# A change to a kernel

A Trainium2 kernel in raw Bass for eight cores. Each change is traced through the code before it is run; then its result is given, and at the end why.

## The inputs

From the reference program:

~~~python
kernel_name = 'mk_seq_postln_d1_jaxref_2048_0b6d9c'
~~~

The reference program's inputs, by name, type and shape, before any split over the cores:

~~~text
L0_attn_x: float32 [4, 2048, 2048]
L0_attn_w_q: float32 [2048, 2048]
L0_attn_w_k: float32 [2048, 2048]
L0_attn_w_v: float32 [2048, 2048]
L0_attn_w_o: float32 [2048, 2048]
L0_attn_gate: float32 [1]
L0_attn_memories: float32 [4, 2048, 2048]
L0_attn_memory_norms: float32 [4, 2048]
L0_ffn_w_up: float32 [4096, 2048]
L0_ffn_w_down: float32 [2048, 4096]
~~~

## The kernel

This version passes the check below. Parts that the changes do not touch are left out, as marked.

~~~python
import math
import numpy as np
import ml_dtypes
from contextlib import ExitStack
import concourse.bass as bass
import concourse.mybir as mybir
from concourse.bass_utils import run_bass_kernel_spmd
F32 = mybir.dt.float32
BF16 = mybir.dt.bfloat16
F8 = mybir.dt.float8e4
ALU = mybir.AluOpType
AX = mybir.AxisListType
AF = mybir.ActivationFunctionType
BF = ml_dtypes.bfloat16
D = 2048
S = 2048
M4 = 4
DI = 4096
NCK = 16
NCI = 32
OWN = 1024
CH = 512
# ... lines 23 to 27 left out
NB8 = 8
QUNITS = ([(oc, 0) for oc in range(4)] + [(oc, 1) for oc in range(4)]
          + [(oc, lc) for oc in range(4, NCK) for lc in (0, 1)]
          + [(oc, lc) for oc in range(NCK) for lc in (2, 3)])
# ... lines 32 to 52 stand in the diff
    xB = dt("xB", [4 * 128, NCK * CH], F32, kind="ExternalInput")
    x_own = dt("x_own", [OWN, D], F32, kind="ExternalInput")
    wqB = dt("wqB", [NCK * 128, NCK * 128], F32, kind="ExternalInput")
# ... lines 56 to 62 stand in the diff
    gate = dt("gate", [1, 1], F32, kind="ExternalInput")
    maskc = dt("maskc", [128, 256], BF16, kind="ExternalInput")
    identb = dt("identb", [128, 128], BF16, kind="ExternalInput")
    ident4 = dt("ident4", [4, 4], F32, kind="ExternalInput")
    onesrf = dt("onesrf", [1, 128], F32, kind="ExternalInput")
    onescf = dt("onescf", [128, 1], F32, kind="ExternalInput")
    out = dt("out", [OWN, D], F32, kind="ExternalOutput")
    wup8 = dt("wup8", [8 * 128, NCK * CH], F8, kind="Internal")
    wdn8 = dt("wdn8", [4 * 128, NCI * CH], F8, kind="Internal")
    x2d = dt("x2d", [OWN, D], F32, kind="Internal")
    sigd = dt("sigd", [NCK * 128, OWN], BF16, kind="Internal")
    root = ExitStack()
    with root:
        def sem(name):
            return root.enter_context(nc.semaphore(name))
        base = (int(nc.sbuf_base) + 31) // 32 * 32
        def tile(name, parts, cols, dtype, at):
            return nc.alloc_sbuf_tensor_at(name, [parts, cols], dtype, offset=base + at)
        idb = tile("idb", 128, 128, BF16, 212544)
        onerf = tile("onerf", 1, 128, F32, 212000)
        onecf = tile("onecf", 128, 1, F32, 211968)
        gb = tile("gb", 128, 2, F32, 211680)
        wtilb = tile("wtilb", 128, M4, F32, 211648)
        coefb = tile("coefb", 128, 8 * M4, F32, 211520)
# ... lines 87 to 94 left out
        lsT = tile("lsT", 128, NCK * OWN, BF16, 98304)
# ... lines 96 to 106 left out
        rawT = tile("rawT", 4, OWN, F32, 204800)
        kw = tile("kw", 128, NCK * 256, BF16, 131072)
        vw = tile("vw", 128, NCK * 256, BF16, 139264)
        kT = [tile("kT0", 128, 2 * S, BF16, 147456), tile("kT1", 128, 2 * S, BF16, 65536)]
        vv = [tile("vv0", 128, 16 * 256, BF16, 155648), tile("vv1", 128, 16 * 256, BF16, 73728)]
# ... lines 112 to 123 stand in the diff
        yb = [tile("yb0", 128, D, F32, 180224), tile("yb1", 128, D, F32, 188416)]
        mag = tile("mag", 128, D, F32, 196608)
        xq = tile("xq", 128, D, BF16, 204800)
        xqT = tile("xqT", 128, 8 * D, BF16, 65536)
        wup = [tile("wup%d" % j, 128, NCK * CH, F8, 131072 + 8192 * j if j < 6 else 98304 + 8192 * (j - 6))
               for j in range(8)]
        wdn = [tile("wdn%d" % u, 128, NCI * CH, F8, at) for u, at in enumerate((65536, 81920, 114688, 98304))]
        rA, rB, rC = (tile("r%d" % i, 128, DI, BF16, at) for i, at in enumerate((57344, 180224, 188416)))
# ... lines 132 to 145 left out
        ps_all = root.enter_context(nc.psum_tensor("ps_all", [128, 4096], F32))
        ps = [ps_all[:, i * 512:(i + 1) * 512] for i in range(8)]
        psb_all = ps_all.bitcast(BF16)
        psb = [psb_all[:, i * 1024:(i + 1) * 1024] for i in range(8)]
        v_own, s_own = sem("v_own"), sem("s_own")
        owned = {"v": 0, "s": 0}
        def vset(ins):
            owned["v"] += 1
            ins.then_inc(v_own, 1)
            nc.vector.wait_ge(v_own, owned["v"])
# ... lines 156 to 158 left out
            nc.scalar.wait_ge(s_own, owned["s"])
        const_in, mn_in = sem("const_in"), sem("mn_in")
        x0_in = [sem("x0_in%d" % i) for i in range(4)]
        x_in = [sem("x_in%d" % i) for i in range(4)]
# ... lines 163 to 169 stand in the diff
        s_mm, mx_v, p_s, n_v, tb_mm, pt_ev = (
            sem(n) for n in ("s_mm", "mx_v", "p_s", "n_v", "tb_mm", "pt_ev"))
        ac_mm, ac_ev = sem("ac_mm"), sem("ac_ev")
        g_sig, g_mm, g_v, sw_red = (sem(n) for n in ("g_sig", "g_mm", "g_v", "sw_red"))
# ... lines 174 to 180 stand in the diff
        th_v = sem("th_v")
        wo_in = [sem("wo_in%d" % i) for i in range(4)]
        wu_in = [sem("wu_in%d" % i) for i in range(8)]
        wd_in = [sem("wd_in%d" % i) for i in range(4)]
        x2_in = [sem("x2_in%d" % i) for i in range(4)]
        xr_in, x2_st = [sem("xr_in0"), sem("xr_in1")], [sem("x2_st0"), sem("x2_st1")]
        out_st = [sem("out_st%d" % i) for i in range(4)]
        cell_mm, cell_ev = sem("cell_mm"), sem("cell_ev")
        l1a_v, l1_s, l1b_v, x2_s, l1c_v, mag_s, xq_v = (
            sem(n) for n in ("l1a_v", "l1_s", "l1b_v", "x2_s", "l1c_v", "mag_s", "xq_v"))
        tr_mm, tr_ev = sem("tr_mm"), sem("tr_ev")
        s2_v, sq_s, rq_v = (sem(n) for n in ("s2_v", "sq_s", "rq_v"))
        l2a_v, l2_s, l2b_v, ob_s = (sem(n) for n in ("l2a_v", "l2_s", "l2b_v", "ob_s"))
        WO, UP, DN = 0, 32, 96
        def bank_of(c):
            return 2 + c % 6
        def piece(i):
            if i < 32:
                j, c = divmod(i, 4)
# ... lines 200 to 207 stand in the diff
            area = (0, 1) if j >= 4 else (step % 2,)
            areas.append(area)
            before.append(max(last_in[a] for a in area))
            for a in area:
# ... lines 212 to 219 left out
        for step in range(NSTEP):
# ... lines 221 to 225 left out
        def pool_program(g):
            def chunk(lc):
                for dq in range(4):
                    g.dma_start(xTb[:, lc * 8192 + dq * 2048: lc * 8192 + (dq + 1) * 2048],
                                xB.ap()[lc * 128:(lc + 1) * 128, dq * 2048:(dq + 1) * 2048]
                                ).then_inc(x_in[lc] if lc else x0_in[dq], 16)
            def query_weights(oc):
                g.dma_start(wq[oc][:], wqB.ap()[oc * 128:(oc + 1) * 128, :]).then_inc(wq_in[oc], 16)
# ... lines 234 to 237 left out
            g.dma_start(mntb[:], mnB.ap()).then_inc(mn_in, 16)
# ... lines 239 to 243 left out
            for p in range(NPAIR):
                if p:
                    g.wait_ge(ac_mm, CELL["k", p - 1, 7] + 1)
                else:
                    g.wait_ge(q_mm, 32 + 4)
                g.dma_start(kw[:], wkB.ap()[p * 128:(p + 1) * 128, :]).then_inc(k_in, 16)
                if p:
                    g.wait_ge(ac_mm, CELL["v", p - 1, 15] + 1)
# ... lines 252 to 288 stand in the diff
                g.dma_start(x2d.ap()[b * 128:(b + 1) * 128, :], yb[b % 2][:]).then_inc(x2_st[b % 2], 16)
            for b in range(6):
                keep(b)
                g.wait_ge(x2_st[b % 2], 16 * (b // 2 + 1))
                g.wait_ge(mag_s, b + 1)
                g.dma_start(yb[b % 2][:], x_own.ap()[(b + 2) * 128:(b + 3) * 128, :]).then_inc(xr_in[b % 2], 16)
            keep(6)
            g.wait_ge(cell_mm, UP)
# ... lines 297 to 299 left out
            g.wait_ge(cell_mm, UP + 32)
            g.dma_start(wdn[0][:], wdn8.ap()[0:128, :]).then_inc(wd_in[0], 16)
            g.dma_start(wdn[2][:], wdn8.ap()[256:384, :]).then_inc(wd_in[2], 16)
            g.wait_ge(cell_mm, UP + 48)
            g.dma_start(wdn[1][:, 0:8192], wdn8.ap()[128:256, 0:8192]).then_inc(wd_in[1], 16)
            g.wait_ge(cell_mm, DN)
# ... lines 306 to 314 left out
        def sync_program(sy):
            for dst, given in ((idb, identb), (onerf, onesrf), (onecf, onescf), (id4, ident4),
                               (maskb, maskc), (mntf, mnB)):
                sy.dma_start(dst[:], given.ap()).then_inc(const_in, 16)
            sy.dma_start(gb[0:1, 0:1], gate.ap()).then_inc(const_in, 16)
            for n in range(32):
                oc, lc = QUNITS[n]
                sy.wait_ge(q_ev, n + 1)
                sy.dma_start(sigd.ap()[oc * 128:(oc + 1) * 128, lc * CH:(lc + 1) * CH], sig[n % 3][:]
                             ).then_inc(sig_st[n % 3], 16)
            for i in range(128):
                buf = i % 4
                if i >= 4:
                    sy.wait_ge(sw_red, i - 3)
                if i < 64:
                    rb, chb = divmod(i, 8)
                    part = wupB.ap()[rb * 128:(rb + 1) * 128, chb * 1024:(chb + 1) * 1024]
                else:
                    rb, chb = divmod(i - 64, 16)
                    part = wdnB.ap()[rb * 128:(rb + 1) * 128, chb * 1024:(chb + 1) * 1024]
                sy.dma_start(swst[buf][:], part).then_inc(sw_in[buf], 16)
# ... lines 336 to 347 stand in the diff
                if i + 2 < NP:
                    fetch(i + 2)
            for ss in range(8):
                sy.wait_ge(ob_s, ss + 1)
                sy.dma_start(out.ap()[ss * 128:(ss + 1) * 128, :], yd[ss % 4][:]).then_inc(out_st[ss % 4], 16)
# ... lines 353 to 361 stand in the diff
            for n, (oc, lc) in enumerate(QUNITS):
                t.wait_ge(wq_in[oc], 16)
                if n >= 4:
# ... lines 365 to 367 left out
                for dc in range(NCK):
                    if n == 0 and dc % 4 == 0:
                        t.wait_ge(x0_in[dc // 4], 16)
                    mm = t.matmul(ps[n % 4][:, 0:CH], wq[oc][:, dc * 128:(dc + 1) * 128],
                                  xTb[:, lc * 8192 + dc * CH: lc * 8192 + (dc + 1) * CH],
                                  start=(dc == 0), stop=(dc == NCK - 1))
                mm.then_inc(q_mm, 1)
                if 2 <= n < 34:
                    raw(n - 2)
            def free_cell(cell):
                i = CELL[cell]
                if i >= 2:
                    t.wait_ge(ac_ev, i - 1)
                return ps[4 + i % 2]
            def keys(p, n):
                hip, st = divmod(n, 4)
                t.wait_ge(k_in, 16 * (p + 1))
                dst = free_cell(("k", p, n))
                for dc in range(NCK):
                    mm = t.matmul(dst[:, 0:CH], kw[:, dc * 256 + hip * 128: dc * 256 + hip * 128 + 128],
                                  xTb[:, st * 8192 + dc * CH: st * 8192 + (dc + 1) * CH],
                                  start=(dc == 0), stop=(dc == NCK - 1))
                mm.then_inc(ac_mm, 1)
            def values(p, kb):
                t.wait_ge(v_in, 16 * (p + 1))
                dst = free_cell(("v", p, kb))
                c0 = (kb // 4) * 8192 + (kb % 4) * 128
                for dc in range(NCK):
                    mm = t.matmul(dst[:, 0:256], xTb[:, c0 + dc * CH: c0 + dc * CH + 128],
                                  vw[:, dc * 256:(dc + 1) * 256], start=(dc == 0), stop=(dc == NCK - 1))
                mm.then_inc(ac_mm, 1)
            for n in range(8):
                keys(0, n)
                if n == 1:
                    t.wait_ge(q_ev, NQ)
                    t.wait_ge(g_sig, 1)
                    t.matmul(ps[2][:, 0:1], onerf[:, :], rr[0:1, 15:16], start=True, stop=True).then_inc(g_mm, 1)
                    t.wait_ge(sg_all, 1)
                    for oc in range(NCK):
                        mm = t.matmul(ps[0][0:1, 0:M4], sbarF[:, oc:oc + 1], mntf[:, oc * M4:(oc + 1) * M4],
                                      start=(oc == 0), stop=(oc == NCK - 1))
                    mm.then_inc(rel_mm, 1)
                if n == 4:
                    t.wait_ge(wt_v, 1)
                    t.matmul(ps[1][:, 0:M4], onerf[:, :], rr[0:1, 9:13], start=True, stop=True).then_inc(wt_mm, 1)
                    t.wait_ge(raw_v, 2)
                    for ss in range(8):
# ... lines 415 to 429 stand in the diff
                k0 = (h % 2) * S
                qq = qT[:, h * OWN + j * 128: h * OWN + (j + 1) * 128]
                for w in range(2):
                    for c0 in range(0, n, CH):
                        c1 = min(n, c0 + CH)
                        t.matmul(dst[:, w, c0:c1], qq, kT[p % 2][:, k0 + w * OWN + c0: k0 + w * OWN + c1],
                                 start=True, stop=(c1 < n))
                for w in range(2):
                    mm = t.matmul(dst[:, w, n - 128:n], idb[:], maskb[:, w * 128:(w + 1) * 128],
                                  start=False, stop=True)
                mm.then_inc(s_mm, 1)
            def weights_turned(step):
                n = 128 * (step % 8 + 1)
                t.wait_ge(n_v, step + 1)
                for b, s0, s1 in pieces_of[step]:
                    if b >= 2:
                        t.wait_ge(pt_ev, b - 1)
                    for s_ in range(s0, s1):
                        c0 = (s_ % 2) * n + (s_ // 2) * 128
                        mm = t.transpose(psb[6 + b % 2][:, (s_ - s0) * 128:(s_ - s0 + 1) * 128],
                                         pp[step % 3][:, c0:c0 + 128], idb[:])
                    mm.then_inc(tb_mm, 1)
            def outputs(i):
                h, two = divmod(i, 4)
# ... lines 454 to 459 stand in the diff
                    kb = (s_ % 2) * 8 + s_ // 2
                    c0 = 0 if s_ < blocks - 2 else 128
                    mm = t.matmul(dst[:, c0:256], vv[p % 2][:, kb * 256 + (h % 2) * 128: kb * 256 + (h % 2) * 128 + 128],
                                  pt[i % 2][:, s_ * 256 + c0:(s_ + 1) * 256],
# ... lines 464 to 478 stand in the diff
                    outputs((step - 3) // 2)
                if step == SUM_STEP:
                    t.wait_ge(swred_v, 1)
                    dst = free_cell(("w", step, 0))
                    t.matmul(dst[0:1, 0:1], pm[:, 0:1], onecf[:, 0:1], start=True, stop=True)
                    t.matmul(dst[0:1, 1:2], pm[:, 1:2], onecf[:, 0:1], start=True, stop=True).then_inc(ac_mm, 1)
                if step == THR_STEP:
# ... lines 486 to 528 stand in the diff
                    i = 2 * ss + h2
                    if i >= 2:
                        t.wait_ge(tr_ev, i - 1)
                    for j in range(8):
                        dc = h2 * 8 + j
# ... lines 534 to 550 stand in the diff
                n = 4 * ss + k
                t.wait_ge(rq_v, n + 1)
                t.wait_ge(tr_ev, 16 + n - 1)
                for j in range(8):
                    mm = t.transpose(psb[n % 2][:, j * 128:(j + 1) * 128],
                                     rq[n % 2][:, j * 128:(j + 1) * 128], idb[:])
                mm.then_inc(tr_mm, 1)
            for ss in range(8):
                t.wait_ge(tr_ev, 2 * ss + 2)
                for j in range(8):
                    c = UP + 8 * ss + j
                    dst = cell_bank(c)
                    if ss == 0:
                        t.wait_ge(wu_in[j], 16)
                    for dc in range(NCK):
                        mm = t.matmul(dst, xqT[:, ss * D + dc * 128: ss * D + (dc + 1) * 128],
                                      wup[j][:, dc * CH:(dc + 1) * CH],
                                      start=(dc == 0), stop=(dc == NCK - 1))
                    mm.then_inc(cell_mm, 1)
# ... lines 570 to 573 left out
            for ss in range(8):
                t.wait_ge(tr_ev, 16 + 4 * (ss + 1))
                for u in range(4):
                    c = DN + 4 * ss + u
                    dst = cell_bank(c)
                    if ss == 0:
                        t.wait_ge(wd_in[u], 32 if u == 1 else 16)
                    for ic in range(NCI):
                        mm = t.matmul(dst, rqT[ss][:, ic * 128:(ic + 1) * 128],
                                      wdn[u][:, ic * CH:(ic + 1) * CH],
                                      start=(ic == 0), stop=(ic == NCI - 1))
                    mm.then_inc(cell_mm, 1)
# ... lines 586 to 588 left out
        def scalar_program(s):
            s.wait_ge(const_in, 112)
            s.activation(rr[0:1, 15:16], gb[0:1, 0:1], AF.Sigmoid).then_inc(g_sig, 1)
            for n in range(NQ):
# ... lines 593 to 595 left out
                s.activation(qneg[n % 2][:], ps[n % 4][:, 0:CH], AF.Relu, scale=-1.0).then_inc(q_relu, 1)
                s.wait_ge(q_relu, n + 1)
                s.activation(qexp[n % 2][:], qneg[n % 2][:], AF.Exp, scale=-1.0).then_inc(q_exp, 1)
            def taken(cell):
                kind, p, n = cell
                i = CELL[cell]
                bank = ps[4 + i % 2]
# ... lines 603 to 608 stand in the diff
                    h, two = divmod(p, 4)
                    dst, given = lsT[:, h * OWN + two * 256: h * OWN + (two + 1) * 256], bank[:, 0:256]
                if kind == "w":
                    dst, given = (swr[0:1, 0:2], bank[0:1, 0:2]) if p == SUM_STEP else (sw4[:, 0:4], bank[:, 0:4])
                s.wait_ge(ac_mm, i + 1)
                s.activation(dst, given, AF.Copy).then_inc(ac_ev, 1)
            def weights_taken(step):
                i, half = divmod(step, 2)
                for b, s0, s1 in pieces_of[step]:
                    s.wait_ge(tb_mm, b + 1)
                    if i >= 2:
                        s.wait_ge(ac_mm, CELL["o", i - 2, 0] + 1)
                    dst = pt[i % 2][:, s0 * 256:s1 * 256].rearrange("p (c w) -> p c w", w=256)
                    s.activation(dst[:, :, half * 128:(half + 1) * 128],
                                 psb[6 + b % 2][:, 0:(s1 - s0) * 128].rearrange("p (c w) -> p c w", w=128), AF.Copy
                                 ).then_inc(pt_ev, 1)
            def rel_weights():
                s.wait_ge(rel_v, 1)
                s.activation(rr[0:1, 9:13], rr[0:1, 5:9], AF.Exp).then_inc(rel_exp, 1)
            for n in range(8):
# ... lines 629 to 647 stand in the diff
                    if step >= 3:
                        s.wait_ge(tb_mm, piece_end[step - 3])
# ... lines 650 to 670 stand in the diff
                    s.wait_ge(tr_mm, i + 1)
                    s.activation(xqT[:, ss * D + h2 * 1024: ss * D + (h2 + 1) * 1024],
                                 psb[i % 2][:, 0:1024], AF.Copy).then_inc(tr_ev, 1)
            s.wait_ge(th_v, NP)
            for b in range(8):
                y = yb[b % 2][:]
# ... lines 677 to 679 left out
                s.activation(y, y, AF.Identity, bias=nb1[:, b:b + 1], scale=rs1[:, b:b + 1]).then_inc(x2_s, 1)
# ... lines 681 to 685 left out
                s.activation(mag[:], y, AF.Identity, bias=magc[:, 0:1], scale=qs1[:, b:b + 1]).then_inc(mag_s, 1)
# ... lines 687 to 692 left out
            for ss in range(8):
                s.wait_ge(s2_v, ss + 1)
                for k in range(4):
# ... lines 696 to 698 left out
                    s.activation(sq[n % 2][:], rbuf[ss][:, k * 1024:(k + 1) * 1024], AF.Square,
                                 scale=s2c[:, ss:ss + 1]).then_inc(sq_s, 1)
# ... lines 701 to 704 left out
            for b in range(8):
# ... lines 706 to 709 left out
                s.activation(y, y, AF.Identity, bias=nb2[:, b:b + 1], scale=rs2[:, b:b + 1]).then_inc(ob_s, 1)
        def vector_program(v):
            def magnitude(i):
                buf = i % 4
                v.wait_ge(sw_in[buf], 16 * (i // 4 + 1))
                v.reduce_sum(swpart[:, i:i + 1], swst[buf][:], AX.X, apply_absolute_value=True
                             ).then_inc(sw_red, 1)
            mags = 0
            for n, (oc, lc) in enumerate(QUNITS):
                if lc < 2:
                    v.wait_ge(q_relu, n + 1)
                    v.tensor_single_scalar(qT[:, oc * OWN + lc * CH: oc * OWN + (lc + 1) * CH],
                                           ps[n % 4][:, 0:CH], ATT_SCALE, ALU.mult).then_inc(q_cp, 1)
                v.wait_ge(q_exp, n + 1)
                if n >= 3:
                    v.wait_ge(q_ev, n - 2)
                    v.wait_ge(raw_mm, min(32, n - 2))
                    v.wait_ge(sig_st[n % 3], 16 * len(range(n % 3, min(n, 32), 3)))
                v.scalar_tensor_tensor(sig[n % 3][:], ps[n % 4][:, 0:CH], 0.0, qexp[n % 2][:], ALU.max, ALU.add,
                                       accum_out=sbar[:, oc * 4 + lc: oc * 4 + lc + 1]).then_inc(q_ev, 1)
                if n == 34:
                    v.wait_ge(raw_mm, 32)
# ... lines 732 to 738 stand in the diff
            vset(v.tensor_reduce(sbarF[:], sbar[:].rearrange("p (c l) -> p c l", l=4), AX.X, ALU.add))
            v.nop().then_inc(sg_all, 1)
            v.wait_ge(g_mm, 1)
            vset(v.tensor_copy(gb[:, 0:1], ps[2][:, 0:1]))
            v.tensor_scalar(gb[:, 1:2], gb[:, 0:1], -1.0, 1.0, ALU.mult, ALU.add).then_inc(g_v, 1)
            v.wait_ge(rel_mm, 1)
            vset(v.tensor_single_scalar(rr[0:1, 0:M4], ps[0][0:1, 0:M4], 1.0 / S, ALU.mult))
            vset(v.reduce_max(rr[0:1, 4:5], rr[0:1, 0:M4], AX.X))
            v.tensor_single_scalar(rr[0:1, 5:9], rr[0:1, 0:M4], rr[0:1, 4:5], ALU.subtract).then_inc(rel_v, 1)
# ... lines 748 to 750 left out
            v.tensor_single_scalar(rr[0:1, 9:13], rr[0:1, 9:13], rr[0:1, 14:15], ALU.mult).then_inc(wt_v, 1)
# ... lines 752 to 756 left out
            for ss in range(8):
                v.tensor_mul(coefb[:, ss * M4:(ss + 1) * M4], coefb[:, ss * M4:(ss + 1) * M4], wtilb[:]
                             ).then_inc(coef_v, 1)
# ... lines 760 to 763 left out
            def divided(step):
# ... lines 765 to 768 left out
                v.tensor_scalar(pp[step % 3][:, 0:2 * n], pp[step % 3][:, 0:2 * n], rden[:, c:c + 1], gb[:, 1:2],
                                ALU.mult, ALU.mult).then_inc(n_v, 1)
            def mean_parts():
                v.wait_ge(sw_red, 128)
                vset(v.reduce_sum(pm[:, 0:1], swpart[:, 0:64], AX.X))
                v.reduce_sum(pm[:, 1:2], swpart[:, 64:128], AX.X).then_inc(swred_v, 1)
            def thresholds():
                v.wait_ge(ac_ev, CELL["w", SUM_STEP, 0] + 1)
                vset(v.tensor_scalar(swr[0:1, 2:4], swr[0:1, 0:2], 1.0 / (D * DI), Q_EPS, ALU.mult, ALU.max))
                v.tensor_single_scalar(swr[0:1, 4:6], swr[0:1, 2:4], 0.5, ALU.mult).then_inc(swsc_v, 1)
# ... lines 779 to 793 stand in the diff
                c = step % 4
                v.wait_ge(s_mm, step + 1)
# ... lines 796 to 802 stand in the diff
                    mean_parts()
                if step == SUM_STEP + 1:
                    thresholds()
                if step == PIECE_STEP - 1:
                    v.wait_ge(ac_ev, CELL["w", THR_STEP, 0] + 1)
                if step >= PIECE_STEP and halves < 2 * NA:
# ... lines 809 to 845 stand in the diff
                if ht == 0:
                    v.wait_ge(xr_in[ss % 2], 16 * (ss // 2 + 1))
                v.wait_ge(cell_mm, c + 1)
                v.tensor_tensor(y, ps[bank_of(c)], y, ALU.add).then_inc(cell_ev, 1)
                v.wait_ge(cell_ev, c + 1)
                s0 = (ss % 2) * 24 + ht * 6
                vset(v.bn_stats(st1[:, s0:s0 + 6], y))
# ... lines 853 to 856 left out
            def ln1_scale(b):
                v.wait_ge(l1_s, b + 1)
                vset(v.reciprocal(rs1[:, b:b + 1], sd1[:, b:b + 1]))
                v.tensor_scalar(nb1[:, b:b + 1], mv1[:, 2 * b:2 * b + 1], -1.0, rs1[:, b:b + 1],
                                ALU.mult, ALU.mult).then_inc(l1b_v, 1)
            def x_scale(b):
# ... lines 863 to 866 left out
                v.tensor_single_scalar(qs1[:, b:b + 1], qs1[:, b:b + 1], 127.0, ALU.mult).then_inc(l1c_v, 1)
# ... lines 868 to 944 left out
        o_st = sem("o_st")
# ... lines 946 to 958 left out
    return np.concatenate([tri, other], axis=1).astype(BF)
# ... lines 960 to 970 left out
def _blocked(w, width):
    rows, cols = w.shape
    b = w.reshape(rows // 128, 128, cols // width, width).transpose(2, 1, 0, 3)
    return np.ascontiguousarray(b.reshape(cols // width * 128, rows // 128 * width))
def kernel(**inputs):
    cst = _consts()
    f32 = lambda name: np.asarray(inputs[name], dtype=np.float32)
    f32c = lambda a: np.ascontiguousarray(np.asarray(a, dtype=np.float32))
    shared = {
        "wqB": _blocked(f32("L0_attn_w_q").T, 128),
        "wkB": _blocked(f32("L0_attn_w_k").T, 256),
        "wvB": _blocked(f32("L0_attn_w_v").T, 256),
        "woB": _blocked(f32("L0_attn_w_o").T, CH),
        "wupB": _blocked(f32("L0_ffn_w_up").T, CH),
# ... lines 985 to 992 stand in the diff
    in_maps = []
    for core in range(8):
        h = core % 2
        own, other = own_rows(h), own_rows(1 - h)
        xb = xall[core // 2]
        in_maps.append({
            **shared, "xB": _blocked(xb[np.concatenate([own, other])].T, CH), "x_own": f32c(xb[own]),
# ... lines 1000 to 1003 left out
    for core in range(8):
        outp[core // 2, own_rows(core % 2)] = np.asarray(res.results[core]["out"])
    return outp
~~~

## The check

Each version is built for the chip and then run in the instruction-level simulator with its race detector on. The run must end, and the outputs must be finite and agree with the reference within bounds. A version can fail by a data race, a semaphore race, a deadlock, NaN or inf, wrong values, a read of memory that it has not written, or a refusal by the build. The simulator fills memory that was never written with NaN and refuses most reads of bytes that still belong to an earlier tile. The race detector takes semaphore waits and drains, with what follows from them, as order. Queue order serves between TensorE's matmuls and transposes, except in the row-tile case below; on another engine it does not order a compute instruction's write after an earlier compute instruction's read, whatever the distance. It also counts as data races, when nothing orders them, two engines on one PSUM bank and 32-partition quadrant, reads included; two matmuls from different row tiles of one tiling mode into one bank and quadrant; and two Pool instructions in which different Q7 cores both read or both write the same 16 partitions, the cores being counted from each operand's start partition. A wait on an engine's compute instruction covers its earlier compute instructions. Most reads of SBUF or PSUM bytes last written under another tensor's name are refused, padding included.

## Change 1, to the kernel above

~~~diff
--- before.py
+++ after.py
@@ -32,21 +32,25 @@
 NQ = len(QUNITS)
 NPAIR = 8
 NSTEP = 16 * NPAIR
-MAG_Q, MAG_KV = 32, 20
-SUM_STEP, THR_STEP, PIECE_STEP = 41, 43, 46
+MAG_Q, MAG_KV = 48, 14
+SUM_STEP, THR_STEP, PIECE_STEP, LAST_PAIR = 45, 47, 50, 112
+FIRST_MEM = {123: [0], 124: [1], 125: [2], 126: [3], 127: [4], 128: [5], 129: [6, 7]}
+def beside(step):
+    p, t = divmod(step, 16)
+    if step >= NSTEP or (t >= 8 and p == NPAIR - 1):
+        return [("m", 0, ss) for ss in FIRST_MEM.get(step, [])]
+    return [("v", p, t), ("v", p, 8 + t)] if t < 8 else [("k", p + 1, t - 8)]
 def cell_order():
-    cells = [("k", 0, n) for n in range(8)] + [("v", 0, n) for n in range(16)]
+    cells = [("k", 0, n) for n in range(8)]
     for step in range(NSTEP + 2):
-        p, t = divmod(step, 16)
-        if p < NPAIR - 1:
-            cells += [("k", p + 1, t)] if t < 8 else [("v", p + 1, 2 * t - 16), ("v", p + 1, 2 * t - 15)]
+        cells += beside(step)
         if step % 2 and step >= 3:
             cells.append(("o", (step - 3) // 2, 0))
         if step in (SUM_STEP, THR_STEP):
             cells.append(("w", step, 0))
     return {c: i for i, c in enumerate(cells)}
 CELL = cell_order()
-NA, NP = 40, 64
+NA, NP = 30, 64
 def build_program():
     nc = bass.Bass("TRN2", target_bir_lowering=False)
     dt = nc.dram_tensor
@@ -56,7 +60,7 @@
     wkB = dt("wkB", [8 * 128, NCK * 256], F32, kind="ExternalInput")
     wvB = dt("wvB", [8 * 128, NCK * 256], F32, kind="ExternalInput")
     woB = dt("woB", [4 * 128, NCK * CH], F32, kind="ExternalInput")
-    memB = dt("memB", [32 * 128, NCK * 256], F32, kind="ExternalInput")
+    memB = dt("memB", [16 * 128, NCK * CH], F32, kind="ExternalInput")
     mnB = dt("mnB", [128, NCK * M4], F32, kind="ExternalInput")
     wupB = dt("wupB", [8 * 128, NCK * CH], F32, kind="ExternalInput")
     wdnB = dt("wdnB", [4 * 128, NCI * CH], F32, kind="ExternalInput")
@@ -112,12 +116,12 @@
         pt = [tile("pt0", 128, 16 * 256, BF16, 81920), tile("pt1", 128, 16 * 256, BF16, 90112)]
         pp = [tile("pp%d" % i, 128, S, BF16, 163840 + 4096 * i) for i in range(3)]
         sigT = tile("sigT", 128, NCK * OWN, BF16, 131072)
-        scrB1 = tile("scrB1", 128, 1024, F32, 163840)
-        scrB2 = tile("scrB2", 128, 1024, F32, 172032)
-        membuf = [tile("membuf0", 128, M4 * NCK * 256, BF16, 0),
-                  tile("membuf1", 128, M4 * NCK * 256, BF16, 32768)]
-        mtok = [tile("mtok0", 128, 8 * 256, BF16, 65536), tile("mtok1", 128, 8 * 256, BF16, 69632)]
-        wst = [tile("wst0", 128, 2048, F32, 188416), tile("wst1", 128, 2048, F32, 196608)]
+        ring = (0, 16384, 32768, 188416)
+        memt = [tile("mem%d" % i, 128, NCK * CH, BF16, at) for i, at in enumerate(ring)]
+        acc = [tile("acc0", 128, 8 * CH, F32, 49152), tile("acc1", 128, 8 * CH, F32, 81920)]
+        mtok = tile("mtok", 128, 8 * CH, BF16, 65536)
+        wstA = [tile("wstA0", 128, 2048, F32, 188416), tile("wstA1", 128, 2048, F32, 196608)]
+        wstM = [tile("wstM0", 128, 2048, F32, 163840), tile("wstM1", 128, 2048, F32, 73728)]
         tnb = tile("tnb", 128, 2048, BF16, 176128)
         tout = [tile("tout0", 128, 2048, F8, 180224), tile("tout1", 128, 2048, F8, 182272)]
         wos = [tile("wos%d" % i, 128, NCK * CH, BF16, 16384 * i) for i in range(4)]
@@ -163,7 +167,7 @@
         wq_in = [sem("wq_in%d" % i) for i in range(NCK)]
         k_in, v_in, sig_in = sem("k_in"), sem("v_in"), sem("sig_in")
         sw_in = [sem("sw_in%d" % i) for i in range(4)]
-        mem_in = [sem("mem_in0"), sem("mem_in1")]
+        mem_in = [sem("mem_in%d" % i) for i in range(4)]
         q_mm, q_cp, q_ev, q_relu, q_exp, raw_mm, raw_v = (
             sem(n) for n in ("q_mm", "q_cp", "q_ev", "q_relu", "q_exp", "raw_mm", "raw_v"))
         sig_st = [sem("sig_st%d" % i) for i in range(3)]
@@ -174,7 +178,7 @@
         sg_all = sem("sg_all")
         rel_mm, rel_v, rel_exp, wt_v, wt_mm = (sem(n) for n in ("rel_mm", "rel_v", "rel_exp", "wt_v", "wt_mm"))
         rawt_mm, coef_v = sem("rawt_mm"), sem("coef_v")
-        m_mm, m_s, m_v = (sem(n) for n in ("m_mm", "m_s", "m_v"))
+        m_mm, m_ev = sem("m_mm"), sem("m_ev")
         swred_v, swsc_v = sem("swred_v"), sem("swsc_v")
         t_mm, t_ev = sem("t_mm"), sem("t_ev")
         wt_in, wt_st = [sem("wt_in0"), sem("wt_in1")], [sem("wt_st0"), sem("wt_st1")]
@@ -200,8 +204,12 @@
                 return wup8, wupB, j, c * 2048
             u, c = divmod(i - 32, 8)
             return wdn8, wdnB, u, c * 2048
-        def pieces_m(n):
-            return NA + max(0, min(NP - NA, (NP - NA) * (n - 2) // 50))
+        def pieces_m(i):
+            return NA + max(0, min(NP - NA, (NP - NA) * (i - 4) // 96))
+        def mem_slot(k):
+            return k % 4 if k else 3
+        def mem_full(k):
+            return 16 * 4 * len([i for i in range(k + 1) if mem_slot(i) == mem_slot(k)])
         areas, last_in, before = [], {0: -1, 1: -1}, []
         for step in range(NSTEP):
             j = step % 8
@@ -252,37 +260,49 @@
                 else:
                     g.wait_ge(q_mm, 32 + 8)
                 g.dma_start(vw[:], wvB.ap()[p * 128:(p + 1) * 128, :]).then_inc(v_in, 16)
+            def memory(k):
+                for dq in range(4):
+                    g.dma_start(memt[mem_slot(k)][:, dq * 2048:(dq + 1) * 2048],
+                                memB.ap()[k * 128:(k + 1) * 128, dq * 2048:(dq + 1) * 2048]
+                                ).then_inc(mem_in[mem_slot(k)], 16)
+            def sigma(dcs):
+                for dc in dcs:
+                    g.dma_start(sigT[:, dc * OWN:(dc + 1) * OWN], sigd.ap()[dc * 128:(dc + 1) * 128, :]
+                                ).then_inc(sig_in, 16)
+            g.wait_ge(th_v, NA)
+            memory(0)
+            for i in range(3):
+                g.wait_ge(sig_st[i], 16 * len(range(i, 32, 3)))
+            g.wait_ge(ac_mm, CELL["k", 7, 7] + 1)
+            sigma(range(0, 4))
+            g.wait_ge(s_mm, LAST_PAIR)
+            sigma(range(8, 12))
+            g.wait_ge(ac_mm, CELL["o", 55, 0] + 1)
+            sigma(range(12, 16))
             g.wait_ge(ac_mm, CELL["v", 7, 15] + 1)
-            for et in range(8):
-                buf = et % 2
-                if et >= 2:
-                    g.wait_ge(m_mm, 8 * (et - 1))
-                for m in range(M4):
-                    i = et * M4 + m
-                    g.dma_start(membuf[buf][:, m * 4096:(m + 1) * 4096], memB.ap()[i * 128:(i + 1) * 128, :]
-                                ).then_inc(mem_in[buf], 16)
-                if et == 0:
-                    g.wait_ge(ac_mm, CELL["o", 55, 0] + 1)
-                    for i in range(3):
-                        g.wait_ge(sig_st[i], 16 * len(range(i, 32, 3)))
-                    for oc in range(NCK):
-                        g.dma_start(sigT[:, oc * OWN:(oc + 1) * OWN], sigd.ap()[oc * 128:(oc + 1) * 128, :]
-                                    ).then_inc(sig_in, 16)
+            sigma(range(4, 8))
+            for k in range(1, 16):
+                if k == 3:
+                    g.wait_ge(ac_mm, CELL["m", 0, 7] + 1)
+                elif k >= 5:
+                    g.wait_ge(m_mm, 8 * (k - 4))
+                memory(k)
             for ht in range(4):
-                g.wait_ge(m_mm, 56 if ht < 2 else 64)
+                g.wait_ge(m_mm, (8 * 12, 8 * 13, 8 * 14, 8 * 14)[ht])
+                if ht == 3:
+                    g.wait_ge(m_ev, 24)
                 for dq in range(4):
                     g.dma_start(wos[ht][:, dq * 2048:(dq + 1) * 2048],
                                 woB.ap()[ht * 128:(ht + 1) * 128, dq * 2048:(dq + 1) * 2048]
                                 ).then_inc(wo_in[ht], 16)
-                if ht == 1:
-                    g.wait_ge(th_v, NP)
-                    g.wait_ge(wt_st[0], 16 * (NP // 2))
-                    g.wait_ge(wt_st[1], 16 * (NP // 2))
-                    for b in range(2):
-                        g.dma_start(yb[b][:], x_own.ap()[b * 128:(b + 1) * 128, :]).then_inc(xr_in[b], 16)
+            g.wait_ge(th_v, NP)
+            g.wait_ge(wt_st[0], 16 * (NP // 2))
+            g.wait_ge(wt_st[1], 16 * (NP // 2))
+            for b in range(2):
+                if b:
+                    g.wait_ge(m_mm, 120)
+                g.dma_start(yb[b][:], x_own.ap()[b * 128:(b + 1) * 128, :]).then_inc(xr_in[b], 16)
             for j in range(6):
-                if j == 4:
-                    g.wait_ge(m_v, 64)
                 g.dma_start(wup[j][:], wup8.ap()[j * 128:(j + 1) * 128, :]).then_inc(wu_in[j], 16)
             def keep(b):
                 g.wait_ge(x2_s, b + 1)
@@ -336,12 +356,16 @@
             sy.wait_ge(sw_red, 128)
             def fetch(i):
                 kept, given, row, col = piece(i)
+                wst = wstA if i < NA else wstM
                 sy.dma_start(wst[i % 2][:], given.ap()[row * 128:(row + 1) * 128, col:col + 2048]
                              ).then_inc(wt_in[i % 2], 16)
             fetch(0)
             fetch(1)
             for i in range(NP):
                 kept, given, row, col = piece(i)
+                if i + 2 == NA:
+                    sy.wait_ge(n_v, NSTEP)
+                    sy.wait_ge(ac_mm, len(CELL))
                 sy.wait_ge(th_v, i + 1)
                 sy.dma_start(kept.ap()[row * 128:(row + 1) * 128, col:col + 2048], tout[i % 2][:]
                              ).then_inc(wt_st[i % 2], 16)
@@ -353,9 +377,9 @@
             for i in range(4):
                 sy.wait_ge(out_st[i], 32)
         def tensor_program(t):
-            t.wait_ge(mn_in, 16)
             def raw(n):
                 oc, lc = QUNITS[n]
+                t.wait_ge(mn_in, 16)
                 t.wait_ge(q_ev, n + 1)
                 t.matmul(ps[6 + lc][0:M4, 0:CH], mntb[:, oc * M4:(oc + 1) * M4], sig[n % 3][:],
                          start=(oc == 0), stop=(oc == NCK - 1)).then_inc(raw_mm, 1)
@@ -415,15 +439,19 @@
                         mm = t.matmul(ps[3][:, ss * M4:(ss + 1) * M4], rawT[0:M4, ss * 128:(ss + 1) * 128],
                                       id4[0:M4, 0:M4], start=True, stop=True)
                     mm.then_inc(rawt_mm, 1)
-            for kb in range(16):
-                values(0, kb)
             t.wait_ge(coef_v, 8)
             t.wait_ge(g_v, 1)
+            def retrieve(k, ss, dst):
+                for dc in range(NCK):
+                    mm = t.matmul(dst[:, 0:CH], sigT[:, dc * OWN + ss * 128: dc * OWN + (ss + 1) * 128],
+                                  memt[mem_slot(k)][:, dc * CH:(dc + 1) * CH],
+                                  start=(dc == 0), stop=(dc == NCK - 1))
+                return mm
             def scored(step):
                 p, h, j = step // 16, step // 8, step % 8
                 n = 128 * (j + 1)
                 if step % 16 == 0:
-                    t.wait_ge(ac_ev, CELL["v", p, 15] + 1)
+                    t.wait_ge(ac_ev, CELL["k", p, 7] + 1)
                 if before[step] >= 0:
                     t.wait_ge(p_s, before[step] + 1)
                 dst = scores(step)
@@ -454,6 +482,7 @@
                 p = h // 2
                 step = 2 * i + 1
                 t.wait_ge(pt_ev, piece_end[step])
+                t.wait_ge(ac_ev, CELL["v", p, 8 + 2 * two + 1] + 1)
                 dst = free_cell(("o", i, 0))
                 blocks = 4 * two + 4
                 for s_ in range(blocks):
@@ -464,15 +493,17 @@
                                   start=(s_ == 0), stop=(s_ == blocks - 1))
                 mm.then_inc(ac_mm, 1)
             for step in range(NSTEP + 2):
-                p, u = divmod(step, 16)
                 if step < NSTEP:
                     scored(step)
-                if p < NPAIR - 1:
-                    if u < 8:
-                        keys(p + 1, u)
+                for kind, p_, n in beside(step):
+                    if kind == "k":
+                        keys(p_, n)
+                    elif kind == "v":
+                        values(p_, n)
                     else:
-                        values(p + 1, 2 * u - 16)
-                        values(p + 1, 2 * u - 15)
+                        t.wait_ge(sig_in, 256)
+                        t.wait_ge(mem_in[mem_slot(0)], mem_full(0))
+                        retrieve(0, n, free_cell(("m", 0, n))).then_inc(ac_mm, 1)
                 if 1 <= step <= NSTEP:
                     weights_turned(step - 1)
                 if step % 2 and step >= 3:
@@ -486,43 +517,36 @@
                     t.wait_ge(swsc_v, 1)
                     dst = free_cell(("w", step, 0))
                     t.matmul(dst[:, 0:4], onerf[:, :], swr[0:1, 2:6], start=True, stop=True).then_inc(ac_mm, 1)
-            t.wait_ge(sig_in, 256)
             t.wait_ge(p_s, NSTEP)
+            t.wait_ge(ac_ev, len(CELL))
             def turned(oc):
-                t.wait_ge(m_v, 8 * (oc // 2 + 1))
-                if oc == 0:
-                    t.wait_ge(ac_ev, len(CELL))
+                t.wait_ge(m_ev, 32 * (oc // 4 + 1) - 8)
                 if oc >= 2:
                     t.wait_ge(t_ev, oc - 1)
                 for ss in range(8):
-                    c0 = ss * 256 + (oc % 2) * 128
-                    mm = t.transpose(psb[4 + oc % 2][:, ss * 128:(ss + 1) * 128],
-                                     mtok[(oc // 2) % 2][:, c0:c0 + 128], idb[:])
+                    c0 = ss * CH + (oc % 4) * 128
+                    mm = t.transpose(psb[6 + oc % 2][:, ss * 128:(ss + 1) * 128], mtok[:, c0:c0 + 128], idb[:])
                 mm.then_inc(t_mm, 1)
-            for et in range(8):
-                buf = et % 2
-                t.wait_ge(mem_in[buf], 64 * (et // 2 + 1))
-                for ss in range(8):
-                    grp = 2 * (ss % 2)
-                    n = 8 * et + ss
-                    if n >= 2:
-                        t.wait_ge(m_v, n - 1)
-                    for m in range(M4):
-                        for dc in range(NCK):
-                            mm = t.matmul(ps[grp + m // 2][:, (m % 2) * 256:(m % 2) * 256 + 256],
-                                          sigT[:, dc * OWN + ss * 128: dc * OWN + (ss + 1) * 128],
-                                          membuf[buf][:, (m * NCK + dc) * 256:(m * NCK + dc + 1) * 256],
-                                          start=(dc == 0), stop=(dc == NCK - 1))
-                    mm.then_inc(m_mm, 1)
-                    if et and ss in (2, 5):
-                        turned(2 * et - 2 + (ss == 5))
-            turned(14)
-            turned(15)
-            t.wait_ge(t_ev, 16)
+            for i in range(120):
+                k, ss = divmod(i + 8, 8)
+                if ss == 0:
+                    t.wait_ge(mem_in[mem_slot(k)], mem_full(k))
+                if i >= 6:
+                    t.wait_ge(m_ev, i - 5)
+                retrieve(k, ss, ps[i % 6]).then_inc(m_mm, 1)
+                if k >= 4 and k % 4 == 0 and ss % 2:
+                    turned(k - 4 + ss // 2)
             def cell_bank(c):
                 if c >= 6:
                     t.wait_ge(cell_ev, c - 5)
                 return ps[bank_of(c)]
+            def projected(ss, ht, dcs):
+                for dc in dcs:
+                    mm = t.matmul(ps[bank_of(WO + 4 * ss + ht)],
+                                  lsT[:, dc * OWN + ss * 128: dc * OWN + (ss + 1) * 128],
+                                  wos[ht][:, dc * CH:(dc + 1) * CH],
+                                  start=(dc == 0), stop=(dc == NCK - 1))
+                return mm
             def x_turned(ss):
                 t.wait_ge(xq_v, ss + 1)
                 for h2 in range(2):
@@ -534,17 +558,26 @@
                         mm = t.transpose(psb[i % 2][:, j * 128:(j + 1) * 128],
                                          xq[:, dc * 128:(dc + 1) * 128], idb[:])
                     mm.then_inc(tr_mm, 1)
+            for ht in range(3):
+                t.wait_ge(m_ev, 117 + ht)
+                t.wait_ge(wo_in[ht], 64)
+                projected(0, ht, range(12))
+                if ht < 2:
+                    turned(12 + 2 * ht)
+                    turned(13 + 2 * ht)
+            t.wait_ge(t_ev, 16)
+            for ht in range(3):
+                projected(0, ht, range(12, NCK)).then_inc(cell_mm, 1)
             for ss in range(8):
                 for ht in range(4):
                     c = WO + 4 * ss + ht
-                    dst = cell_bank(c)
+                    if c < 3:
+                        continue
                     if ss == 0:
+                        t.wait_ge(m_ev, 120)
                         t.wait_ge(wo_in[ht], 64)
-                    for dc in range(NCK):
-                        mm = t.matmul(dst, lsT[:, dc * OWN + ss * 128: dc * OWN + (ss + 1) * 128],
-                                      wos[ht][:, dc * CH:(dc + 1) * CH],
-                                      start=(dc == 0), stop=(dc == NCK - 1))
-                    mm.then_inc(cell_mm, 1)
+                    cell_bank(c)
+                    projected(ss, ht, range(NCK)).then_inc(cell_mm, 1)
                     if ht == 1 and ss >= 2:
                         x_turned(ss - 2)
             def r_turned(ss, k):
@@ -603,6 +636,11 @@
                 if kind == "k":
                     hip, st = divmod(n, 4)
                     dst, given = kT[p % 2][:, hip * S + st * CH: hip * S + (st + 1) * CH], bank[:, 0:CH]
+                elif kind == "m":
+                    s.wait_ge(ac_mm, i + 1)
+                    s.activation(acc[0][:, n * CH:(n + 1) * CH], bank[:, 0:CH], AF.Copy,
+                                 scale=coefb[:, n * M4:n * M4 + 1]).then_inc(ac_ev, 1)
+                    return
                 elif kind == "v":
                     dst, given = vv[p % 2][:, n * 256:(n + 1) * 256], bank[:, 0:256]
                 elif kind == "o":
@@ -629,19 +667,17 @@
                 taken(("k", 0, n))
                 if n == 1:
                     rel_weights()
-            for kb in range(16):
-                taken(("v", 0, kb))
+            s.wait_ge(coef_v, 8)
             for step in range(NSTEP + 3):
-                p, u = divmod(step, 16)
-                more = p < NPAIR - 1
+                cells = beside(step)
                 if 2 <= step <= NSTEP + 1:
                     weights_taken(step - 2)
                 if step % 2 == 0 and step >= 4:
                     taken(("o", (step - 4) // 2, 0))
                 if step - 1 in (SUM_STEP, THR_STEP):
                     taken(("w", step - 1, 0))
-                if more and u >= 8:
-                    taken(("v", p + 1, 2 * u - 16))
+                if len(cells) == 2 and step < NSTEP:
+                    taken(cells.pop(0))
                 if step < NSTEP:
                     n = 128 * (step % 8 + 1)
                     s.wait_ge(mx_v, step + 1)
@@ -650,21 +686,8 @@
                     s.activation(pp[step % 3][:, 0:2 * n].rearrange("p (w c) -> p w c", w=2), scores(step), AF.Exp,
                                  bias=nmax[:, step % 4:step % 4 + 1], accum_out=den[:, step % 4:step % 4 + 1]
                                  ).then_inc(p_s, 1)
-                if more and u < 8:
-                    taken(("k", p + 1, u))
-                if more and u >= 8:
-                    taken(("v", p + 1, 2 * u - 15))
-            s.wait_ge(coef_v, 8)
-            for n in range(64):
-                et, ss = divmod(n, 8)
-                grp, off = 2 * (ss % 2), 512 * (n % 2)
-                s.wait_ge(m_mm, n + 1)
-                if n >= 2:
-                    s.wait_ge(m_v, n - 1)
-                s.activation(scrB1[:, off:off + 256], ps[grp][:, 0:256], AF.Copy,
-                             scale=coefb[:, ss * M4:ss * M4 + 1])
-                s.activation(scrB1[:, off + 256:off + 512], ps[grp + 1][:, 0:256], AF.Copy,
-                             scale=coefb[:, ss * M4 + 2:ss * M4 + 3]).then_inc(m_s, 1)
+                for cell in cells:
+                    taken(cell)
             def x_taken(ss):
                 for h2 in range(2):
                     i = 2 * ss + h2
@@ -732,7 +755,7 @@
                     for lc_ in range(2):
                         v.tensor_copy(rawT[0:M4, lc_ * CH:(lc_ + 1) * CH], ps[6 + lc_][0:M4, 0:CH]
                                       ).then_inc(raw_v, 1)
-                if n >= NQ - MAG_Q:
+                for _ in range(1 + n % 2 if n >= NQ - 32 else 0):
                     magnitude(mags)
                     mags += 1
             v.wait_ge(q_ev, NQ)
@@ -779,15 +802,16 @@
             def ternary_half(n):
                 i, second = divmod(n, 2)
                 thr = thrup if i < 32 else thrdn
+                wst = (wstA if i < NA else wstM)[i % 2]
                 if not second:
                     v.wait_ge(wt_in[i % 2], 16 * (i // 2 + 1))
                     if i:
                         v.wait_ge(th_v, i)
-                    vset(v.tensor_scalar(tnb[:], wst[i % 2][:], -1.0, thr, ALU.mult, ALU.is_gt))
+                    vset(v.tensor_scalar(tnb[:], wst[:], -1.0, thr, ALU.mult, ALU.is_gt))
                 else:
                     if i >= 2:
                         v.wait_ge(wt_st[i % 2], 16 * (i // 2))
-                    v.scalar_tensor_tensor(tout[i % 2][:], wst[i % 2][:], thr, tnb[:],
+                    v.scalar_tensor_tensor(tout[i % 2][:], wst[:], thr, tnb[:],
                                            ALU.is_gt, ALU.subtract, saturate=False).then_inc(th_v, 1)
             halves = 0
             for step in range(NSTEP):
@@ -796,7 +820,7 @@
                 v.tensor_reduce(nmax[:, c:c + 1], scores(step), AX.XY, ALU.max, negate=True).then_inc(mx_v, 1)
                 if step:
                     divided(step - 1)
-                for _ in range(min(2, 128 - mags)):
+                for _ in range(min(2 if step % 8 < 4 else 1, 128 - mags)):
                     magnitude(mags)
                     mags += 1
                 if step == SUM_STEP - 1:
@@ -809,37 +833,39 @@
                     ternary_half(halves)
                     halves += 1
             divided(NSTEP - 1)
-            while halves < 2 * NA:
-                ternary_half(halves)
-                halves += 1
             v.memset(magc[:], MAGIC)
-            v.wait_ge(coef_v, 8)
             def gated(oc):
                 cols = slice(oc * OWN, (oc + 1) * OWN)
                 v.wait_ge(t_mm, oc + 1)
-                v.scalar_tensor_tensor(lsT[:, cols], psb[4 + oc % 2][:, 0:1024], gb[:, 0:1], lsT[:, cols],
+                v.scalar_tensor_tensor(lsT[:, cols], psb[6 + oc % 2][:, 0:1024], gb[:, 0:1], lsT[:, cols],
                                        ALU.mult, ALU.add).then_inc(t_ev, 1)
-            for n in range(64):
-                et, ss = divmod(n, 8)
-                grp, off = 2 * (ss % 2), 512 * (n % 2)
-                v.wait_ge(m_s, n + 1)
-                v.scalar_tensor_tensor(scrB2[:, off:off + 256], ps[grp][:, 256:512],
-                                       coefb[:, ss * M4 + 1:ss * M4 + 2], scrB1[:, off:off + 256],
-                                       ALU.mult, ALU.add)
-                vset(v.scalar_tensor_tensor(scrB2[:, off + 256:off + 512], ps[grp + 1][:, 256:512],
-                                            coefb[:, ss * M4 + 3:ss * M4 + 4],
-                                            scrB1[:, off + 256:off + 512], ALU.mult, ALU.add))
-                if et >= 2:
-                    v.wait_ge(t_mm, 2 * et - 2)
-                v.tensor_add(mtok[et % 2][:, ss * 256:(ss + 1) * 256],
-                             scrB2[:, off:off + 256], scrB2[:, off + 256:off + 512]).then_inc(m_v, 1)
-                if et and ss in (3, 6):
-                    gated(2 * et - 2 + (ss == 6))
-                for i in range(pieces_m(n), pieces_m(n + 1)):
-                    ternary_half(2 * i)
-                    ternary_half(2 * i + 1)
-            gated(14)
-            gated(15)
+            v.wait_ge(ac_ev, len(CELL))
+            for i in range(120):
+                k, ss = divmod(i + 8, 8)
+                et, m = divmod(k, 4)
+                coef = coefb[:, ss * M4 + m:ss * M4 + m + 1]
+                sums = acc[min(et, 1)][:, ss * CH:(ss + 1) * CH]
+                v.wait_ge(m_mm, i + 1)
+                if m and i >= 8:
+                    v.wait_ge(m_ev, i - 7)
+                if m == 0:
+                    v.tensor_scalar(sums, ps[i % 6][:, 0:CH], coef, None, ALU.mult).then_inc(m_ev, 1)
+                elif m < 3:
+                    v.scalar_tensor_tensor(sums, ps[i % 6][:, 0:CH], coef, sums, ALU.mult, ALU.add).then_inc(m_ev, 1)
+                else:
+                    if et:
+                        v.wait_ge(t_mm, 4 * et)
+                    v.scalar_tensor_tensor(mtok[:, ss * CH:(ss + 1) * CH], ps[i % 6][:, 0:CH], coef, sums,
+                                           ALU.mult, ALU.add).then_inc(m_ev, 1)
+                if k >= 4 and m == 0 and ss >= 2 and ss % 2 == 0:
+                    gated(k - 4 + ss // 2 - 1)
+                if k >= 4 and m == 1 and ss == 0:
+                    gated(k - 5 + 3)
+                for piece_ in range(pieces_m(i), pieces_m(i + 1)):
+                    ternary_half(2 * piece_)
+                    ternary_half(2 * piece_ + 1)
+            for oc in range(12, 16):
+                gated(oc)
             def wo_cell(ss, ht):
                 c = WO + 4 * ss + ht
                 y = yb[ss % 2][:, ht * CH:(ht + 1) * CH]
@@ -985,8 +1011,8 @@
         "wdnB": _blocked(f32("L0_ffn_w_down").T, CH),
         "mnB": _blocked(f32("L0_attn_memory_norms").T, M4),
     }
-    mem4 = f32("L0_attn_memories").reshape(M4, NCK, 128, 8, 256).transpose(3, 0, 2, 1, 4)
-    shared["memB"] = np.ascontiguousarray(mem4.reshape(32 * 128, NCK * 256))
+    mem4 = f32("L0_attn_memories").reshape(M4, NCK, 128, 4, CH).transpose(3, 0, 2, 1, 4)
+    shared["memB"] = np.ascontiguousarray(mem4.reshape(16 * 128, NCK * CH))
     gaten = f32c(np.asarray(inputs["L0_attn_gate"]).reshape(1, 1))
     xall = np.asarray(inputs["L0_attn_x"], dtype=np.float32)
     nc = build_program()
~~~

### Trace

1. The diff, hunk by hunk.
 - Constants: `MAG_Q, MAG_KV = 48, 14`, steps 45/47/50, `LAST_PAIR` 112, `NA` 30. New `beside`; `cell_order` moves values into their own pair's steps and adds eight "m" cells.
 - `memB` becomes [2048, 8192].
 - Tiles: `memt` at 0, 16384, 32768, 188416; `acc` at 49152, 81920; `mtok` at 65536; `wstA`, `wstM`.
 - Semaphores: four `mem_in`, `m_mm`, `m_ev`. Helpers `mem_slot`, `mem_full`, `pieces_m`.
 - Pool: `memory`, `sigma` in four parts, new waits for `wos`, `yb`, `wup`.
 - Sync: `fetch` picks a staging pair, with a wait at i=28.
 - Tensor: `mn_in` wait into `raw`, `retrieve`, moved values, retrieval loop of 120, split `projected`.
 - Scalar: "m" case in `taken`, new order, old memory loop gone.
 - Vector: magnitude rates, staging choice, retrieval accumulation, `gated`.
 - Host: `mem4` reshaped.

2. Magnitude counts. Units 32..63 give 16·1+16·2 = 48 = `MAG_Q`. The line that consumes `MAG_KV` is left out; under the old constants 128-32 at two a step needs 48 steps, past `mean_parts` at step 40, so the passing code must consume 20 there. Now 66 remain; 12 per eight steps gives 60 after step 39 and six more by step 42. `mean_parts` runs at step 44. The count closes.

3. Does the cell order agree between tensor and scalar? Tensor at a step: beside cells, then "o", then "w". Scalar takes the previous step's "o" and "w" first, then the first of two cells, the exp, then the rest. Step 45: v-or-k cell, o 21, w; scalar at 46: o (46-4)//2 = 21, then w. Step 129: m6, m7, o63; scalar at 129 takes both m cells after the `step < NSTEP` test fails, and o63 at 130. Same order.

4. Can `free_cell` stall? With a, b, o at one step, a needs cell i-2, at worst the previous step's b, taken after the previous exp. b needs the previous "o", taken at the start of the scalar's step. o needs a, taken before the exp. At the end m6 needs o62, m7 needs m5, o63 needs m6, whose scalar turn follows `weights_taken(127)`, fed by step 128. No cycle.

5. Are values ready for outputs? `outputs(i)` runs at step 2i+3 and reads kb up to 8+2·two+1; that cell is issued at step 16p+2·two+1 for the even head. `t.wait_ge(ac_ev, CELL["v", p, 8 + 2 * two + 1] + 1)` covers it and all lower ones. Keys of a pair end at step 16p-1, and `scored` waits for `CELL["k", p, 7] + 1`. Buffers alternate by pair; a kT buffer's old score reads are ordered by s_mm, mx_v and the exp. `vw` for p waits v(p-1,15), at step 16(p-1)+7, before its need at 16p. Closed.

6. Does moving staging hang the ternary work? One half per step from 50 makes 60 halves by step 109, pieces 0..29. Sync at i=28 waits for `n_v` 128 before storing piece 28. Piece 28 needs wt_st[0] ≥ 224 (14 stores, 0..26), piece 29 needs wt_st[1] ≥ 224 (1..27) and fetch 29, issued at i=27. Both run without sync, so th_v reaches 30 and the steps continue. Piece 30 then goes to `wstM0` (163840, pp0 and pp1) and 31 to `wstM1` (vv1). `n_v` 128 and `ac_mm` at len(CELL) cover pp's and vv1's readers. No hang.

7. First memory load: `g.wait_ge(th_v, NA)` then slot 3, bytes 188416..204800, exactly the two `wstA` tiles. Pieces from 30 use `wstM`, so nothing fetches there again. Closed.

8. `sigT`, 2048 bytes per dc at 131072: dc 0..3 over kw, wait k(7,7); 8..11 over kT0, wait s_mm 112, the end of pair 6; 12..15 over vv0, wait o55; 4..7 over vw, wait v(7,15). The sigd stores are waited. Tensor at step 123 waits `sig_in` 256 = 16·16, and v(7,15) is at step 119, so the request can be met.

9. Ring. Slot 3 holds k = 0, 3, 7, 11, 15; `mem_full(3)` is 128. memory(1), (2) cover xTb after v(7,15); memory(3) waits m(0,7); k=4 is slot 0's first use. k=5 waits m_mm 8, which is k=1 finished; k=15 waits 88, k=11 finished. Each batch starts after the previous batch was waited on by the tensor engine, so no semaphore count mixes. Layout: row k·128+p, column dc·512+c with k = 4·et+m, matching `retrieve`.

10. Accumulation. acc0 lies over xTb's last chunk; scalar writes it after `ac_mm`, later than v(7,15). Vector waits `ac_ev` at len(CELL). For i ≥ 8 with m nonzero, m_ev ≥ i-7 covers the write at i-8. With m = 0 no such wait exists: is the overwrite of acc1 at i=56 after the read at i=48 unordered, since vector queue order does not serve? `v.wait_ge(m_mm, i + 1)` follows tensor's `t.wait_ge(m_ev, i - 5)`, so instructions through i-6 are complete. Ordered. pt readers under acc1 are covered by the `ac_ev` wait.

11. PSUM. Retrieval uses banks 0..5, freed by m_ev i-5; transposes use 6, 7, freed by `t_ev`. Before the loop `p_s` 128 and the full `ac_ev` release scores, cells and weight transposes. The PSUM page of the Trainium skill makes same bank and quadrant a collision, reads included; no two engines meet here. ScalarE and VectorE read PSUM fp32 or bf16, legal, and write SBUF.

12. `turned`/`gated`. turned(0) follows i=25 and waits m_ev 24; gated(0) follows vector i=26. turned(2) at i=29 needs t_ev 1; gated(3) is at i=32. Middle: k=8 gives turned 4..7, and gated(7) falls at k=9. `mtok` rewrite at k=7 waits t_mm 4. The last four: turned(12) needs m_ev 120 and t_ev 11; gated(12..15) follow the loop. No cycle. `pieces_m` reaches 64 at i=100, before the end.

13. Split projection. Cells 0..2 use banks 2, 3, 4, last held by i = 116, 117, 118; m_ev 117+ht frees each. Does dc 0..11 of `lsT` have its gate applied? gated(11) follows i=96 on vector, and m_ev 117 covers earlier vector instructions. dc 12..15 waits t_ev 16. Intervening transposes touch only banks 6, 7, so the zero region of banks 2..4 keeps its bits. Cell 3 in bank 5 waits m_ev 120.

14. Later reuse. wos0..2 wait k = 12, 13, 14, each slot's last; wos3 over acc0 waits m_ev 24, the end of et=0. yb0 waits every tout store; yb1 waits m_mm 120. `wup` over sigT, wstM0 and tnb comes after m_mm 120 and th_v 64. xqT over mtok, wstM1 and acc1 follows xq_v, behind all vector work.

15. Smaller edits. `mn_in` in `raw` precedes every printed read of `mntb`; the constants reach tensor through g_sig. `s.wait_ge(coef_v, 8)` depends only on rawt, wt and earlier vector work. `tensor_scalar(..., coef, None, ALU.mult)` omits the second operation; whether the builder has a default is not printed, a small doubt only.

16. Weighing: no fault was found. The riskiest access is the unguarded-looking `sums` overwrite at m = 0, closed by `t.wait_ge(m_ev, i - 5)` behind `m_mm`. The version is forecast to pass, with residual doubt over hidden tile placements.

Verdict before the run: it passes the check (chance of passing: 85 in 100).

### Result

The version passed the check. It also gave the right result on a Trainium2 chip.

## Why change 1 passed

A near version failed with a data race:

~~~text
RaceCondition: Single-core race (core 0)
WRITE(wos0_118) without proper synchronization with prior op READ(mem0_104) which is PE instruction #8366, but this WRITE is only synchronized with PE instructions through #8341. The current op is SDMA packets on SWDGE queue 0 (qPoolDynamic) engines 0,1,2,3,4,5,6,7,8,9,10,11,12,13,14,15 (#129 on engine 0).
Prior Instruction I-10778 :  PE Matmult out=[dt.float32@ps_all_set+512:[[4096, 128], [1, 512]]] in=[dt.bfloat16@mem0_104_set:[[8192, 128], [1, 512]], dt.bfloat16@sigT_103_set+128:[[16384, 128], [1, 128]]] start_tensor_calc=True stop_tensor_calc=False tile_size=(128, 128) tile_position=(0, 0) 
[cut]
~~~

From that version to this one:

~~~diff
--- before.py
+++ after.py
@@ -208,5 +208,5 @@
             return NA + max(0, min(NP - NA, (NP - NA) * (i - 4) // 96))
         def mem_slot(k):
-            return k % 4 - 1 if k % 4 else 3
+            return k % 4 if k else 3
         def mem_full(k):
             return 16 * 4 * len([i for i in range(k + 1) if mem_slot(i) == mem_slot(k)])
~~~

The easiest place to break is the reuse of the ring for `wos`. `wos[0]` starts at byte 0, the address of `mem0`, and its loads wait only for `m_mm` 8·12 = 96, which means that tile 12 has been read. With `return k % 4 if k else 3`, slot 0 holds k = 4, 8 and 12, slot 1 ends at 13 and slot 2 at 14, so the waits 96, 104 and 112 each name the last reader.

The near version used `k % 4 - 1 if k % 4 else 3`. There slot 0 holds 1, 5, 9 and 13, so the wait for 96 leaves tile 13's reads of `mem0` open. The message shows exactly that: `wos0` written against PE #8366, synchronized through #8341. With the eight transposes of `turned(11)` and the sixteen matmuls of i = 96 in between, #8366 is the first matmul of i = 97 (k = 13, ss = 1). The printed `ps_all_set+512` (bank 1 = 97 % 6) and `sigT_103_set+128` agree.

The rule comes from the check and the message: a DMA write needs a wait that covers TensorE's earlier read of the same bytes. The near version's behaviour on a chip was not run.

The trace in hindsight. The forecast was right. Step 14 decided it: "wos0..2 wait k = 12, 13, 14, each slot's last", and step 9 gave the ring's refills. Step 16 ranked the `sums` overwrite as riskiest instead; step 10 had closed it correctly.

Step 4 is false on odd value steps: "b needs the previous "o"". At step 1 the order is v0, v8, v1, v9, so v9 needs v8, the previous step's second cell, taken after that step's exp. It holds on even value steps from 4 except step 48, where the order k, o, w, v, v makes the second cell need the "w" of step 47, also taken at the start of the scalar's step. No cycle follows in any case.

Step 1 lists a new wait for `wup`; in the diff that loop only loses one, on `m_v`, and is ordered by the waits for `yb` before it. Step 2 inferred 20 old magnitudes from a left-out line; step 10 relied on xTb's unprinted placement. The pass settles step 15's doubt about `None` and the hidden placements for this check.

To carry over. When a change rotates tiles through ring slots that later tensors overlay, list each slot's last tile under the mapping and compare it with the count that the overlaying write waits for.
